# A change to a kernel

A Trainium2 kernel in raw Bass. Each change is traced through the code before it is run; then its result is given, and at the end why.

## The inputs

From the reference program:

~~~python
kernel_name = 'mk_xattn_ffn_d4_seqx_r8_4c4521'
~~~

The reference program's inputs, by name, type and shape:

~~~text
x: float32 [16, 56, 128]
ctx_1024: float32 [16, 1500, 128]
fside_1x16xSxS2_0: float32 [1, 16, 56, 1500]
mask_Bx1x1xS2_ff0: float32 [16, 1, 1, 1500]
L0_xattn_Wq: float32 [128, 128]
L0_xattn_bq: float32 [128]
L0_xattn_Wkv: float32 [128, 256]
L0_xattn_bkv: float32 [256]
L0_xattn_Wo: float32 [128, 128]
L0_xattn_bo: float32 [128]
L0_ffn_ln1_w: float32 [2, 128]
L0_ffn_ln1_b: float32 [2, 128]
L0_ffn_ln2_w: float32 [2, 128]
L0_ffn_ln2_b: float32 [2, 128]
L0_ffn_wq: float32 [2, 128, 128]
L0_ffn_wk: float32 [2, 128, 128]
L0_ffn_wv: float32 [2, 128, 128]
L0_ffn_wo: float32 [2, 128, 128]
L0_ffn_bq: float32 [2, 128]
L0_ffn_bk: float32 [2, 128]
L0_ffn_bv: float32 [2, 128]
L0_ffn_bo: float32 [2, 128]
L0_ffn_gate_w: float32 [2, 128, 8]
L0_ffn_gate_b: float32 [2, 8]
L0_ffn_e_w1: float32 [2, 8, 128, 512]
L0_ffn_e_b1: float32 [2, 8, 512]
L0_ffn_e_w2: float32 [2, 8, 512, 128]
L0_ffn_e_b2: float32 [2, 8, 128]
L1_xattn_ln_m_g: float32 [128]
L1_xattn_ln_m_b: float32 [128]
L1_xattn_ln_l_g: float32 [128]
L1_xattn_ln_l_b: float32 [128]
L1_xattn_Wq: float32 [128, 1024]
L1_xattn_Wkv: float32 [128, 2048]
L1_xattn_Wout: float32 [1024, 128]
L1_ffn_W1: float32 [512, 128]
L1_ffn_b1: float32 [512]
L1_ffn_W2: float32 [128, 512]
L1_ffn_b2: float32 [128]
L2_ffn_gate_w: float32 [128, 8]
L2_ffn_w1: float32 [8, 128, 512]
L2_ffn_w2: float32 [8, 512, 128]
L3_xattn_Wq: float32 [128, 1024]
L3_xattn_Wk: float32 [128, 1024]
L3_xattn_Wv: float32 [128, 1024]
L3_xattn_Wo: float32 [1024, 128]
L3_ffn_W_in: float32 [21840, 128]
L3_ffn_b_in: float32 [21840]
L3_ffn_W_out: float32 [128, 21840]
~~~

## The kernel

This version passes the check below. Parts that the changes do not touch are left out, as marked.

~~~python
from contextlib import ExitStack
import concourse.bass as bass
from concourse import mybir
F32 = mybir.dt.float32
F32R = mybir.dt.float32r
U32 = mybir.dt.uint32
ALU = mybir.AluOpType
ACT = mybir.ActivationFunctionType
X = mybir.AxisListType.X
B, S, D, SK = 16, 56, 128, 1500
H = 16
PAIRS, TP = B // 2, 2 * S
TOK = B * S
HALF = TOK // 2
HQ = H * S
KT = 125
# ... lines 17 to 21 left out
DMA = 16
class Signals:
    def __init__(self, nc, stage):
        self.nc, self.stage, self.stack, self.by_name = nc, stage, ExitStack(), {}
# ... lines 26 to 31 left out
        self.nc, self.dram = nc, dram
# ... lines 33 to 35 left out
    def stage(self, name):
        if self.old is not None:
            self.old.stack.close()
        self.old, self.now = self.now, Signals(self.nc, f"s{self.count}_{name}")
        self.count += 1
        return self.now
    def clear_old(self, eng):
        if self.old is not None:
            for sem in self.old.by_name.values():
                eng.sem_clear(sem)
# ... lines 46 to 57 left out
def alloc(c, stack):
    def sb(name, shape, dt=F32):
        return stack.enter_context(c.nc.sbuf_tensor(f"sb{c.count}_{name}", shape, dt))
    return sb
def stage_load(c):
    nc, d, sg = c.nc, c.dram, c.stage("load")
    with nc.Block() as block:
        @block.sync
        def _(sp):
            sp.dma_start(c.x[:], d["x"].rearrange("(t p) d -> p t d", p=TP)).then_inc(sg["loaded"], DMA)
            sp.dma_start(c.ident[:], d["ident"]).then_inc(sg["loaded"], DMA)
            sp.dma_start(c.ones[:], d["ones"]).then_inc(sg["loaded"], DMA)
            sp.wait_ge(sg["loaded"], 3 * DMA)
def stage_norm(c, src, dst, dst_t=None, affine=None):
    nc, d, sg = c.nc, c.dram, c.stage("norm")
    ps = c.ps
    with ExitStack() as st:
        sb = alloc(c, st)
# ... lines 76 to 83 left out
            def _(sp):
                c.clear_old(sp)
                if affine:
                    for n, name in enumerate(affine):
                        sp.dma_start(gb[:, n, :], name).then_inc(sg["affine_loaded"], DMA)
                    sp.wait_ge(sg["affine_loaded"], 2 * DMA)
# ... lines 90 to 114 left out
            def _(act):
                act.wait_ge(sg["var_ready"], 1)
                act.activation(std[:], var[:], ACT.Sqrt).then_inc(sg["std_ready"], 1)
            if dst_t is not None:
                @block.tensor
                def _(pe):
                    pe.wait_ge(sg["dst_ready"], 1)
                    for t in range(PAIRS):
                        last = pe.transpose(ps[:, t // 4, (t % 4) * TP:(t % 4 + 1) * TP], dst[:, t, :],
                                            c.ident[0:TP, 0:TP])
                    last.then_inc(sg["transposed"], 1)
def stage_fold(c, name, hd, zt, n_out, biased):
    nc, d, sg = c.nc, c.dram, c.stage("fold")
    ps = c.ps
    with ExitStack() as st:
        sb = alloc(c, st)
        w = {k: sb(f"{k}_{name}", [hd, H, D]) for k in ("wqT", "wkT", "wvT", "wo")}
        m = sb(f"m_{name}", [D, H, D])
        qk = sb(f"qk_{name}", [D, B, H, S])
# ... lines 134 to 208 left out
def stage_context_norm(c):
    nc, d, sg = c.nc, c.dram, c.stage("ctxnorm")
    ps = c.ps
    NT = SK // KT
    with ExitStack() as st:
        sb = alloc(c, st)
        raw = sb("cn_raw", [KT, 2, NT, D])
# ... lines 216 to 223 left out
        scale = sb("cn_scale", [KT, 2, NT])
# ... lines 225 to 228 left out
        with nc.Block() as block:
# ... lines 230 to 286 left out
            def _(act):
# ... lines 288 to 291 left out
                def pair(i, final):
                    for j in range(2):
                        act.wait_ge(sg["shift"], i * 2 + (j + 1))
                        act.wait_ge(sg[f"rows_stored_{j}"], i * DMA + DMA)
                        for t in range(NT):
                            last = act.activation(z[:, j, t, :], raw[:, j, t, :], ACT.Identity,
                                                  scale=scale[:, j, t:t + 1], bias=shift[:, j, t:t + 1])
# ... lines 299 to 303 left out
                        for q in range(4):
                            act.wait_ge(sg["transposed"], i * 8 + (4 * j + q + 1))
                            act.activation(zt[:, j, q * 375:(q + 1) * 375], ps[:, 4 * j + q, 0:375], ACT.Identity,
                                           scale=gb[:, 0:1], bias=gb[:, 1:2]).then_inc(sg["zt_ready"], 1)
# ... lines 308 to 320 left out
def stage_attention(c, name, n_in, scale, own_keys, side):
    nc, d, sg = c.nc, c.dram, c.stage(name)
    ps = c.ps
    widths = [KT] * (SK // KT) + ([S] if own_keys else [])
    NT = len(widths)
    NK = sum(widths)
    NKP = KT * NT
    chunks = [(k, 500) for k in range(0, SK, 500)] + ([(SK, S)] if own_keys else [])
    NC = len(chunks)
# ... lines 330 to 332 left out
    S_BANK, U_BANK, A_BANK = 0, 4, 6
    ctx_rows = d["ctx1"] if own_keys else d["ctx"]
    ctx_cols = d["ctx1T"] if own_keys else d["ctxT"]
# ... lines 336 to 338 left out
    def use_of(i, j, u):
        return i * PAIR_USES + (CH + 1 + j * (5 + CH) + u)
    def bank_of(j, u):
        return A_BANK + (CH + 1 + j * (5 + CH) + u) % 2
# ... lines 343 to 346 left out
    def spread(first):
# ... lines 348 to 354 left out
    def slot_of(j, k):
        return S_BANK + 2 * ((j * NT + k) % 2)
# ... lines 357 to 362 left out
    with ExitStack() as st:
        sb = alloc(c, st)
        ct = sb("ct", [D, NK])
        ct_hi = [sb(f"ct_hi{j}", [D, NKP], F32R) for j in range(2)]
        ct_lo = [sb(f"ct_lo{j}", [D, NKP], F32R) for j in range(2)]
        cn = [sb(f"cn{j}", [KT, NT, D]) for j in range(2)]
        qf = sb("qf", [D, HQ])
        q_hi = [sb(f"q_hi{j}", [D, HQ], F32R) for j in range(2)]
        q_lo = [sb(f"q_lo{j}", [D, HQ], F32R) for j in range(2)]
        part_max = sb("part_max", [TP, H // 2, NC])
# ... lines 373 to 376 left out
        negsel = sb("negsel", [16, H // 2, TP])
# ... lines 378 to 381 left out
        u_norm = sb("u_norm", [D, H, TP])
        y_sb = sb("y_sb", [TP, D])
        if side:
            side_rows = sb("side_rows", [TP, H // 2, SK])
            side_cols = sb("side_cols", [KT, NT, HQ])
            mask_rows = sb("mask_rows", [D, SK], F32R)
# ... lines 388 to 396 left out
        with nc.Block() as block:
            @block.sync
            def _(sp):
                c.clear_old(sp)
                sp.dma_start(negsel[:], d["negsel"]).then_inc(sg["constants"], DMA)
                def load_t(n):
                    sp.dma_start(ct[:], ctx_cols[n]).then_inc(sg["t_loaded"], DMA)
                    sp.dma_start(qf[:], d["qk"][n]).then_inc(sg["t_loaded"], DMA)
                def load_n(n, j):
# ... lines 406 to 448 left out
            def _(pe):
                pe.sem_inc(sg["p_applied"], P_BUFS)
                pe.sem_inc(sg["a_full"], GRANTED)
                pe.sem_inc(sg["a_read"], GRANTED)
                for what in ("u_read", "sum_full", "p_ready", "u_made") + (("side_added",) if side else ()):
                    pe.sem_inc(sg[what], 1)
                def maxima(i, j, u, nj, hp, m):
                    k0, kn = chunks[m]
# ... lines 457 to 462 left out
                    last.then_inc(sg["a_full"], 1)
                def turn_maxima(i, j, u, n):
                    pe.wait_ge(sg["max_parts_ready"], n + 1)
                    pe.wait_ge(sg["a_read"], use_of(i, j, u - 1))
                    pe.transpose(ps[0:16, bank_of(j, u), 0:TP], max_parts[:], c.ident[0:TP, 0:TP]).then_inc(sg["a_full"], 1)
                def score(i, j, k, first, a):
                    n = batch(i, j)
                    if a == 0:
                        if k == 0:
                            pe.wait_ge(sg["parts_made"], n + 1)
                        if not (first and j == 0 and k < 2):
                            pe.wait_ge(sg["side_added"] if side else sg["p_ready"], n * NT + k)
# ... lines 475 to 480 left out
                    if k == 0 and a == 0:
                        pe.wait_ge(sg["a_read"], use_of(i, j, GRANTED if first and j == 0 else 0))
# ... lines 483 to 485 left out
                def apply(i, j, k, a):
                    n = batch(i, j)
                    kn = widths[k]
# ... lines 489 to 493 left out
                    last = pe.matmul(ps[:, U_BANK + a, 0:HALF], cn[j][0:kn, k, :],
                                     p_buf[buf_of(j, k)][0:kn, a * HALF:(a + 1) * HALF],
                                     start=(k == 0), stop=(k == NT - 1))
                    if a == 1:
                        last.then_inc(sg["p_applied"], 1)
                def total(i, j, n):
                    pe.wait_ge(sg["p_summed"], n * NT + P_BUFS)
                    pe.wait_ge(sg["a_read"], use_of(i, j, 0))
                    for a in range(2):
                        pe.matmul(ps[:, bank_of(j, a), 0:HALF], c.ones[0:KT, :], p_sum[:, a * HALF:(a + 1) * HALF],
                                  start=True, stop=True).then_inc(sg["a_full"], 1)
# ... lines 505 to 515 stand in the diff
                    pe.wait_ge(sg["constants"], (2 if side else 1) * DMA)
                    pe.wait_ge(sg["rows_loaded_0"], N_LOADS * DMA)
                    for u, (hp, m) in enumerate(todo):
                        maxima(0, 0, u + GRANTED - (CH + 1), 0, hp, m)
                    turn_maxima(0, 0, CH + GRANTED - (CH + 1), 0)
                def pair(i, first, final):
                    for j in range(2):
                        n = batch(i, j)
                        start, ahead = first and j == 0, not (final and j == 1)
                        for k in range(NT):
# ... lines 526 to 530 left out
                            score(i, j, k, first, 0)
                            if k == Y_AT and j == 0 and not first:
                                project(i)
                            if ahead and k == min(plan[j]):
                                pe.wait_ge(sg["high_made"], n + 2)
                                pe.wait_ge(sg["a_read"], use_of(i, j, first_chunk(j)))
                                if side:
# ... lines 538 to 555 left out
                def epilogue():
                    for a in range(2):
                        apply(PAIRS - 1, 1, NT - 1, a)
                    pe.wait_ge(sg["a_read"], use_of(PAIRS - 1, 1, 2))
                    pe.sem_inc(sg["a_full"], CH + 1)
                    pe.sem_inc(sg["a_read"], CH + 1)
# ... lines 562 to 565 left out
            def _(act):
# ... lines 567 to 585 left out
                def pair(i, first, final):
                    for j in range(2):
                        n = batch(i, j)
                        start, ahead = first and j == 0, not (final and j == 1)
                        for k in range(NT):
                            kn = widths[k]
# ... lines 592 to 614 left out
            def _(pool):
                pool.sem_inc(sg["p_summed"], P_BUFS)
                def pair(i, first, final):
                    for j in range(2):
                        n = batch(i, j)
                        for k in range(1, NT):
                            kn = widths[k]
# ... lines 622 to 634 left out
            def _(dve):
# ... lines 636 to 638 left out
                def split_q_low(n, j):
                    dve.tensor_tensor(q_lo[j][:], qf[:], q_hi[j][:].bitcast(F32), ALU.subtract).then_inc(
                        sg["parts_made"], 1)
                def read_maxima(i, j, u, hp, m):
                    k0, kn = chunks[m]
                    bank = bank_of(j, u)
                    dve.wait_ge(sg["a_full"], use_of(i, j, u + 1))
                    if side:
                        dve.wait_ge(sg["a_read"], use_of(i, j, u))
                        dve.sem_inc(sg["chunk_seen"], 1)
                        dve.tensor_tensor_reduce(scratch[:, 0:kn], ps[0:TP, bank, 0:kn], side_rows[:, hp, k0:k0 + kn],
                                                 1.0, -3.0e38, ALU.add, ALU.max,
                                                 part_max[:, hp, m:m + 1]).then_inc(sg["a_read"], 1)
                    else:
                        dve.tensor_reduce(part_max[:, hp, m:m + 1], ps[0:TP, bank, 0:kn], X, ALU.max).then_inc(
                            sg["a_read"], 1)
                def finish_maxima(i, j, u, n, nj):
                    dve.wait_ge(sg["a_read"], use_of(i, j, u))
                    dve.tensor_reduce(row_max[:], part_max[:], X, ALU.max).then_inc(sg["row_max"], 1)
# ... lines 658 to 661 left out
                    dve.tensor_tensor(max_parts[:, H // 2:H], row_max[:], max_hi[:].bitcast(F32),
                                      ALU.subtract).then_inc(sg["max_parts_ready"], 1)
                    bank = bank_of(j, u)
                    dve.wait_ge(sg["a_full"], use_of(i, j, u + 1))
                    dve.tensor_tensor(neg_max[nj][0:16, :].rearrange("p (a c) -> p a c", a=H // 2),
                                      ps[0:16, bank:bank + 1, 0:TP].to_broadcast([16, H // 2, TP]), negsel[:],
                                      ALU.mult).then_inc(sg["a_read"], 1)
                def invert(i, j, n, quarter):
                    if quarter == 0:
                        dve.wait_ge(sg["a_read"], use_of(i, j, 2))
                    cols = slice(quarter * HQ // 4, (quarter + 1) * HQ // 4)
                    dve.reciprocal(recip[:, cols], recip[:, cols]).then_inc(sg["inverted"], 1)
                def normalise(j, n):
                    dve.wait_ge(sg["inverted"], n * 4)
                    dve.wait_ge(sg["u_read"], n + 1)
                    u = u_norm[:, :, (1 - j) * S:(2 - j) * S]
                    dve.tensor_tensor(u, u, recip[:].rearrange("p (h q) -> p h q", q=S), ALU.mult).then_inc(
# ... lines 679 to 688 stand in the diff
                            dve.memset(ct_hi[j][:, NK:NKP].bitcast(F32), 0.0)
                            dve.memset(ct_lo[j][:, NK:NKP].bitcast(F32), 0.0)
                    for j in range(2):
                        dve.memset(neg_max[j][:].bitcast(F32), 0.0)
                    if side:
                        dve.memset(mask_rows[:].bitcast(F32), 0.0)
                    dve.memset(ones_r[:].bitcast(F32), 1.0).then_inc(sg["ones_made"], 1)
                    dve.wait_ge(sg["ones_made"], 1)
                    split_low(0, 0)
                    split_q_low(0, 0)
                    dve.wait_ge(sg["constants"], (2 if side else 1) * DMA)
                    for u, (hp, m) in enumerate(todo):
                        read_maxima(0, 0, u + GRANTED - (CH + 1), hp, m)
                    finish_maxima(0, 0, CH + GRANTED - (CH + 1), 0, 0)
                    if side:
                        dve.wait_ge(sg["side_cols_loaded"], DMA)
                def pair(i, first, final):
                    for j in range(2):
                        n = batch(i, j)
                        start, ahead = first and j == 0, not (final and j == 1)
                        for k in range(NT):
# ... lines 710 to 715 left out
                            if side:
# ... lines 717 to 719 left out
                                src = ps[0:KT, slot_of(j, k):slot_of(j, k) + 2, :]
                                dve.tensor_tensor(two(p_buf[buf_of(j, k)][:]), halves(src), two(side_cols[:, k, :]),
                                                  ALU.add).then_inc(sg["side_added"], 1)
                            if k in (1, 2) and not start:
                                invert(i, j, n, 2 * k - 2)
                                invert(i, j, n, 2 * k - 1)
                            if k == NORM_AT:
                                if not start:
                                    normalise(j, n)
# ... lines 729 to 731 left out
                                split_q_low(n + 1, 1 - j)
                            for u, chunk in coming:
                                read_maxima(i, j, u, *chunk)
                            if k == NT - 1 and ahead:
                                finish_maxima(i, j, first_chunk(j) + CH, n + 1, 1 - j)
                def epilogue():
                    for quarter in range(4):
                        invert(PAIRS, 0, B, quarter)
# ... lines 740 to 745 stand in the diff
        @block.sync
        def _(sp):
            c.clear_old(sp)
            sp.dma_start(y[:], d["y"].rearrange("t p d -> p t d")).then_inc(sg["y_loaded"], DMA)
            sp.wait_ge(sg["y_loaded"], DMA)
        @block.vector
        def _(dve):
            dve.wait_ge(sg["y_loaded"], DMA)
            dve.tensor_tensor(c.x[:], c.x[:], y[:], ALU.add).then_inc(sg["x_added"], 1)
            if biased:
                dve.wait_ge(sg["x_added"], 1)
                dve.tensor_tensor(c.x[:], c.x[:], c.ybias[:].unsqueeze(1).to_broadcast([TP, PAIRS, D]),
                                  ALU.add).then_inc(sg["x_added"], 1)
def stage_store(c):
    nc, d, sg = c.nc, c.dram, c.stage("store")
    with nc.Block() as block:
        @block.sync
        def _(sp):
            c.clear_old(sp)
            sp.dma_start(d["out"].rearrange("(t p) d -> p t d", p=TP), c.x[:]).then_inc(sg["stored"], DMA)
            sp.wait_ge(sg["stored"], DMA)
def stage_own_keys(c, z, zt):
    nc, d, sg = c.nc, c.dram, c.stage("own")
    with nc.Block() as block:
        @block.sync
        def _(sp):
            c.clear_old(sp)
            for j in range(2):
                rows = d["ctx1"][:, SK:SK + S, :].rearrange("(t j) q d -> j q t d", j=2)
                sp.dma_start(rows[j], z[j * S:(j + 1) * S, :, :]).then_inc(sg["stored"], DMA)
            sp.dma_start(d["ctx1T"][:, :, SK:SK + S].rearrange("b p q -> p b q"),
                         zt[:].rearrange("p (b q) -> p b q", q=S)).then_inc(sg["stored"], DMA)
            sp.wait_ge(sg["stored"], 3 * DMA)
def stage_qkv(c, layer, zt, q_t, k_t, v_ext, wo, wo_bias):
    nc, d, sg = c.nc, c.dram, c.stage("qkv")
    ps = c.ps
    with ExitStack() as st:
        sb = alloc(c, st)
# ... lines 784 to 788 left out
            def _(sp):
                c.clear_old(sp)
                for k in ("wq", "wk", "wv"):
                    sp.dma_start(w[k][:], d[f"f0_{k}"][layer]).then_inc(sg["weights"], DMA)
                sp.dma_start(wo[:], d["f0_wo"][layer]).then_inc(sg["weights"], DMA)
                sp.dma_start(bqk[:], d["f0_bqk"][layer]).then_inc(sg["weights"], DMA)
                sp.dma_start(bvo[:], d["f0_bvo"][layer:layer + 1]).then_inc(sg["weights"], DMA)
# ... lines 796 to 811 left out
            def _(act):
                act.wait_ge(sg["weights"], 6 * DMA)
                act.wait_ge(sg["qk_product"], 1)
                act.activation(two(q_t[:]), halves(ps[:, 0:2, :]), ACT.Identity, bias=bqk[:, 0:1]).then_inc(sg["q_ready"], 1)
                act.wait_ge(sg["qk_product"], 2)
                act.activation(two(k_t[:]), halves(ps[:, 2:4, :]), ACT.Identity, bias=bqk[:, 1:2]).then_inc(sg["k_ready"], 1)
# ... lines 818 to 826 left out
def stage_self_attention(c, r, q_t, k_t, v_ext, wo, wo_bias):
    nc, d, sg = c.nc, c.dram, c.stage("self")
    ps = c.ps
    S_BANK, T_BANK, O_BANK, Y_BANK = 0, 4, 6, 7
    G = 4
    with ExitStack() as st:
        sb = alloc(c, st)
# ... lines 834 to 851 left out
        with nc.Block() as block:
            @block.sync
            def _(sp):
                c.clear_old(sp)
                sp.dma_start(head_of[:], d["head_of"]).then_inc(sg["masks"], DMA)
                sp.dma_start(causal[:], d["causal"]).then_inc(sg["masks"], DMA)
# ... lines 858 to 867 left out
            def _(pe):
# ... lines 869 to 889 left out
                def project(n):
                    pe.wait_ge(sg["o_t_ready"], n)
                    pe.matmul(ps[0:TP, Y_BANK, D:2 * D], o_t[:], wo[:], start=True, stop=True).then_inc(
                        sg["y_product"], 1)
# ... lines 894 to 940 left out
            def _(dve):
                def mask(n):
# ... lines 943 to 963 left out
                def add_y(n, i):
                    dve.wait_ge(sg["y_product"], n)
                    rt = r[:, bass.ts(i, 1), :]
                    dve.tensor_tensor(rt, rt, ps[0:TP, Y_BANK:Y_BANK + 1, D:2 * D], ALU.add).then_inc(
                        sg["y_added_or_start"], 1)
# ... lines 969 to 985 left out
    nc, d, sg = c.nc, c.dram, c.stage("top2")
    ps = c.ps
    with ExitStack() as st:
        sb = alloc(c, st)
# ... lines 990 to 1004 left out
            def _(sp):
                c.clear_old(sp)
                sp.dma_start(gw[:], gate_w).then_inc(sg["weights"], DMA)
                sp.dma_start(gb[:], gate_b).then_inc(sg["weights"], DMA)
                sp.dma_start(earlier[:], d["earlier"]).then_inc(sg["weights"], DMA)
# ... lines 1010 to 1020 left out
            def _(act):
                act.wait_ge(sg["less_max"], 1)
                act.activation(ex[:], ex[:], ACT.Exp).then_inc(sg["exp_done"], 1)
# ... lines 1024 to 1051 left out
    nc, d, sg = c.nc, c.dram, c.stage("cap")
    ps = c.ps
    with ExitStack() as st:
        sb = alloc(c, st)
        gw = sb("gw", [D, E])
        same = sb("same", [TP, TP])
        before = sb("before", [TP, TP])
# ... lines 1059 to 1069 left out
            def _(sp):
                c.clear_old(sp)
                sp.dma_start(gw[:], d["f2_gate_w"]).then_inc(sg["weights"], DMA)
                sp.dma_start(same[:], d["same"]).then_inc(sg["weights"], DMA)
                sp.dma_start(before[:], d["before"]).then_inc(sg["weights"], DMA)
# ... lines 1075 to 1089 left out
            def _(act):
                act.wait_ge(sg["less_max"], 1)
                act.activation(pr[:], pr[:], ACT.Exp).then_inc(sg["exp_done"], 1)
# ... lines 1093 to 1127 left out
def stage_experts(c, ht, acc, cw, w1, w2, b1=None, b2=None):
    nc, d, sg = c.nc, c.dram, c.stage("experts")
    ps = c.ps
    F = DFF // 128
    with ExitStack() as st:
        sb = alloc(c, st)
# ... lines 1134 to 1140 left out
        UP, DOWN = 0, 4
# ... lines 1142 to 1244 left out
    nc, sg = c.nc, c.stage("add")
    with nc.Block() as block:
        @block.sync
        def _(sp):
            c.clear_old(sp)
        @block.vector
        def _(dve):
            dve.tensor_tensor(dst[:], dst[:], src[:], ALU.add).then_inc(sg["added"], 1)
# ... lines 1253 to 1255 left out
        sb = alloc(c, st)
# ... lines 1257 to 1274 left out
def layer1_ffn(c):
    with ExitStack() as st:
        sb = alloc(c, st)
# ... lines 1278 to 1280 left out
        nc, d, sg = c.nc, c.dram, c.stage("ternary")
        ps = c.ps
# ... lines 1283 to 1290 left out
        with nc.Block() as block:
            @block.sync
            def _(sp):
                c.clear_old(sp)
                sp.dma_start(w[0][:], d["f1_w1T"]).then_inc(sg["weights"], DMA)
                sp.dma_start(w[1][:], d["f1_w2T"].rearrange("p f d -> p (f d)")).then_inc(sg["weights"], DMA)
                sp.dma_start(b1[:], d["f1_b1"]).then_inc(sg["weights"], DMA)
                sp.dma_start(b2[:], d["f1_b2"]).then_inc(sg["weights"], DMA)
# ... lines 1299 to 1340 left out
            def _(act):
                act.wait_ge(sg["weights"], 4 * DMA)
                for f in range(F):
                    act.wait_ge(sg["up_full"], f + 1)
                    bank = 2 * (f % 3)
                    act.activation(two(g[:, f, :]), halves(ps[:, bank:bank + 2, :]), ACT.Gelu,
                                   bias=b1[:, f:f + 1]).then_inc(sg["gelu_done"], 1)
def layer2_attention(c):
    with ExitStack() as st:
        sb = alloc(c, st)
# ... lines 1351 to 1353 left out
        nc, d, sg = c.nc, c.dram, c.stage("a2")
        ps = c.ps
# ... lines 1356 to 1362 left out
        def slot(bank, t, n=TP):
# ... lines 1364 to 1366 left out
            def _(sp):
                c.clear_old(sp)
                sp.dma_start(k_rows[:], d["own_rows"]).then_inc(sg["loaded"], DMA)
                sp.dma_start(k_cols[:], d["own_cols"]).then_inc(sg["loaded"], DMA)
                sp.dma_start(causal[:], d["causal"]).then_inc(sg["loaded"], DMA)
# ... lines 1372 to 1387 left out
            def _(act):
                act.wait_ge(sg["less_max"], 1)
                act.activation(sc[:], sc[:], ACT.Exp).then_inc(sg["exp_done"], 1)
                act.wait_ge(sg["p_turned"], 1)
                act.activation(p_t[:].rearrange("p (a t) k -> p a (t k)", a=2), ps[0:TP, 2:4, 0:HALF], ACT.Copy).then_inc(
                    sg["p_t_ready"], 1)
# ... lines 1394 to 1417 left out
        sb = alloc(c, st)
# ... lines 1419 to 1425 left out
    nc, d, sg = c.nc, c.dram, c.stage("mask")
    with ExitStack() as st:
        sb = alloc(c, st)
# ... lines 1429 to 1433 left out
            def _(sp):
                c.clear_old(sp)
                sp.dma_start(m[:], d["mask"]).then_inc(sg["loaded"], DMA)
                sp.wait_ge(sg["low"], 1)
                sp.dma_start(d["mask_parts"][:, 0, :], hi[:].bitcast(F32)).then_inc(sg["stored"], DMA)
                sp.dma_start(d["mask_parts"][:, 1, :], lo[:].bitcast(F32)).then_inc(sg["stored"], DMA)
                sp.wait_ge(sg["stored"], 2 * DMA)
            @block.vector
            def _(dve):
                dve.wait_ge(sg["loaded"], DMA)
                dve.tensor_copy(hi[:], m[:]).then_inc(sg["high"], 1)
                dve.wait_ge(sg["high"], 1)
                dve.tensor_tensor(lo[:], m[:], hi[:].bitcast(F32), ALU.subtract).then_inc(sg["low"], 1)
# ... lines 1447 to 1451 left out
        sb = alloc(c, st)
        z = sb("z", [TP, PAIRS, D])
        stage_norm(c, c.x, z)
        nc, d, sg = c.nc, c.dram, c.stage("tree")
# ... lines 1456 to 1476 left out
            def _(sp):
                c.clear_old(sp)
                sp.dma_start(platform[:], d["platform"]).then_inc(sg["constants"], DMA)
                sp.dma_start(fan_less[:], d["fan_less"]).then_inc(sg["constants"], DMA)
# ... lines 1481 to 1572 left out
def program(nc, d):
    with ExitStack() as st:
        c = Core(nc, d)
        sb = alloc(c, st)
        c.x = sb("x", [TP, PAIRS, D])
        c.ident = sb("ident", [128, 128])
        c.ones = sb("ones", [128, 128])
        c.ybias = sb("ybias", [TP, D])
        c.ps = st.enter_context(nc.psum_tensor("ps", [128, 8, 512], F32))
        stage_load(c)
        def attend(name, hd, scale, latents=False, side=False):
            with ExitStack() as inner:
                n_prod = alloc(c, inner)(f"n_{name}", [D, H, D])
                with ExitStack() as prep:
                    z = alloc(c, prep)(f"z_{name}", [TP, PAIRS, D])
                    zt = alloc(c, prep)(f"zt_{name}", [D, TOK])
                    if latents:
                        stage_norm(c, c.x, z, None)
                        stage_norm(c, z, z, zt, affine=(d["ln_l_g"], d["ln_l_b"]))
                        stage_own_keys(c, z, zt)
# ... lines 1593 to 1600 stand in the diff
        if LAST >= 3:
            stage_context_norm(c)
            attend("a1", 64, 64 ** -0.5, latents=True)
        if LAST >= 4:
            layer1_ffn(c)
        if LAST >= 5:
            layer2_attention(c)
        if LAST >= 6:
            layer2_ffn(c)
        if LAST >= 7:
            stage_mask(c)
            attend("a3", 64, 1.0, side=True)
# ... lines 1613 to 1615 left out
def kernel(**a):
# ... lines 1617 to 1629 left out
    ctx = a["ctx_1024"]
# ... lines 1631 to 1654 left out
    side = a["fside_1x16xSxS2_0"]
    put("side_rows", side.reshape(H // 2, TP, SK).transpose(1, 0, 2))
    put("side_cols", side.reshape(HQ, SK // KT, KT).transpose(2, 1, 0))
    mask = a["mask_Bx1x1xS2_ff0"].reshape(B, SK)
# ... lines 1659 to 1678 left out
    own = ctx[:, :S, :]
# ... lines 1680 to 1693 left out
    before = same & (r[None, :] < r[:, None])
# ... lines 1695 to 1703 left out
    dram = {k: nc.dram_tensor(k, v.shape, _mybir.dt.from_np(v.dtype), kind="ExternalInput").ap() for k, v in ins.items()}
    dram["qk"] = nc.dram_tensor("qk", (B, D, HQ), F32, kind="Internal").ap()
    dram["y"] = nc.dram_tensor("y", (PAIRS, TP, D), F32, kind="Internal").ap()
    dram["ctx1"] = nc.dram_tensor("ctx1", (B, SK + S, D), F32, kind="Internal").ap()
    dram["ctx1T"] = nc.dram_tensor("ctx1T", (B, D, SK + S), F32, kind="Internal").ap()
    dram["mask_parts"] = nc.dram_tensor("mask_parts", (B, 2, SK), F32, kind="Internal").ap()
    dram["out"] = nc.dram_tensor("out", (TOK, D), F32, kind="ExternalOutput").ap()
# ... lines 1711 to 1713 left out
~~~

## The check

Each version is built for the chip and then run in the instruction-level simulator with its race detector on. The run must end, and the outputs must be finite and agree with the reference within bounds. A version can fail by a data race, a semaphore race, a deadlock, NaN or inf, wrong values, a read of memory that it has not written, or a refusal by the build. The simulator fills memory that was never written with NaN and refuses most reads of bytes that still belong to an earlier tile.

## Change 1, to the kernel above

~~~diff
--- before.py
+++ after.py
@@ -505,11 +505,10 @@
                 def project(i):
                     pe.wait_ge(sg["u_made"], i * 2 + 1)
                     pe.wait_ge(sg["a_read"], use_of(i, 0, 2))
-                    for a in range(2):
-                        for h in range(H):
-                            last = pe.matmul(ps[0:TP, bank_of(0, 2 + a), 0:64], u_norm[:, h, :],
-                                             n_in[:, h, a * 64:(a + 1) * 64], start=(h == 0), stop=(h == H - 1))
-                        last.then_inc(sg["a_full"], 1)
+                    for h in range(H):
+                        last = pe.matmul(ps[0:TP, bank_of(0, 2), 0:D], u_norm[:, h, :], n_in[:, h, :],
+                                         start=(h == 0), stop=(h == H - 1))
+                    last.then_inc(sg["a_full"], 2)
                 def prologue():
                     pe.wait_ge(sg["high_made"], 1)
                     pe.wait_ge(sg["ones_made"], 1)
@@ -679,10 +678,8 @@
                         sg["u_made"], 1)
                 def read_y(i):
                     dve.wait_ge(sg["y_sb_free"], i)
-                    for a in range(2):
-                        dve.wait_ge(sg["a_full"], use_of(i, 0, 3 + a))
-                        dve.tensor_copy(y_sb[:, a * 64:(a + 1) * 64], ps[0:TP, bank_of(0, 2 + a), 0:64]).then_inc(
-                            sg["a_read"], 1)
+                    dve.wait_ge(sg["a_full"], use_of(i, 0, 4))
+                    dve.tensor_copy(y_sb[:], ps[0:TP, bank_of(0, 2), 0:D]).then_inc(sg["a_read"], 2)
                 def prologue():
                     for j in range(2):
                         if NKP > NK:
@@ -740,6 +737,352 @@
                     normalise(0, B)
                     read_y(PAIRS)
                 emit(dve, prologue, pair, epilogue)
+def stage_row_attention(c, name, n_in, scale, own_keys, side):
+    nc, d, sg = c.nc, c.dram, c.stage(name)
+    ps = c.ps
+    NK = SK + (S if own_keys else 0)
+    NT = -(-NK // KT)
+    NKP = NT * KT
+    chunks = [(0, 390), (390, 390), (780, 388), (1168, 388)] if own_keys else [(0, 500), (500, 500), (1000, 500)]
+    NC = len(chunks)
+    pieces = [(0, 4), (4, 8), (8, NT)]
+    NP = len(pieces)
+    R = 4
+    GROUPS = 2 * B
+    AHEAD = 2
+    BEHIND = 2
+    P_SLOTS, T_BUFS = 8, 3
+    SCORE_BANK, SCORE_BANKS = 0, 3
+    TURN_BANK, U_BANK, MISC_BANK = 3, 5, 7
+    QW = R * TP
+    ctx_rows = d["ctx1"] if own_keys else d["ctx"]
+    ctx_cols = d["ctx1T"] if own_keys else d["ctxT"]
+    LOADS_N = 2 if own_keys else 1
+    def chunks_at(s):
+        g, k = divmod(s + AHEAD + NT, NT)
+        if 0 <= g < GROUPS:
+            for ci in range(R * NC):
+                if ci * NT // (R * NC) == k:
+                    yield g, ci // NC, ci % NC
+    def pieces_at(s):
+        for g in (s // NT, s // NT + 1, s // NT + 2):
+            for r in range(R):
+                for j in range(NP):
+                    last_chunk = (r * NC + NC - 1) * NT // (R * NC)
+                    if 0 <= g < GROUPS and (g - 1) * NT - AHEAD + last_chunk + 1 + j == s:
+                        yield g, r, j
+    def chunk_no(g, r, m):
+        return (g * R + r) * NC + m
+    def piece_no(g, r, j):
+        return (g * R + r) * NP + j
+    def piece_cols(j):
+        return pieces[j][0] * KT, min(pieces[j][1] * KT, NK)
+    def exps_of_tile(g, k):
+        j = next(j for j in range(NP) if k < pieces[j][1])
+        return max(piece_no(g, r, jj) for r in range(R) for jj in range(j + 1)) + 1 if j == NP - 1 else \
+            piece_no(g, R - 1, j) + 1
+    def score_start(g):
+        return (g - 1) * NT - AHEAD
+    FIRST, LAST_SLOT = score_start(0), GROUPS * NT + BEHIND + 6
+    def split_t_at(s):
+        for n in range(B):
+            at = (FIRST, -4)[n] if n < 2 else score_start(2 * n - 2) + 4
+            if n == 0 and s == FIRST:
+                for m in range(NC + 1):
+                    yield n, m
+            elif n and 0 <= s - at < NC + 1:
+                yield n, s - at
+    with ExitStack() as st:
+        sb = alloc(c, st)
+        ct_hi = [sb(f"ct_hi{j}", [D, NK], F32R) for j in range(2)]
+        ct_lo = [sb(f"ct_lo{j}", [D, NK], F32R) for j in range(2)]
+        q_hi = [sb(f"q_hi{j}", [D, HQ], F32R) for j in range(2)]
+        q_lo = [sb(f"q_lo{j}", [D, HQ], F32R) for j in range(2)]
+        cn = [sb(f"cn{j}", [KT, NT, D]) for j in range(2)]
+        raw = sb("raw", [D, NT * D])
+        p = [sb(f"p{u}", [TP, NKP]) for u in range(P_SLOTS)]
+        pt = [sb(f"pt{b}", [KT, QW]) for b in range(T_BUFS)]
+        part_max = sb("part_max", [TP, P_SLOTS, NC])
+        less_max = sb("less_max", [TP, P_SLOTS])
+        part_sum = sb("part_sum", [TP, 2, R, NP])
+        total = sb("total", [TP, R])
+        inverse = sb("inverse", [TP, R])
+        select = sb("select", [R, R, TP])
+        spread = sb("spread", [D, QW])
+        minus = sb("minus", [D, D])
+        scaled = [sb(f"scaled{b}", [D, QW]) for b in range(2)]
+        u_norm = sb("u_norm", [D, H, TP])
+        if side:
+            side_rows = sb("side_rows", [TP, H // 2, SK])
+            mask_rows = sb("mask_rows", [TP, SK])
+        else:
+            zeros = sb("zeros", [TP, 390])
+        def block_of(g, r):
+            return (g % 2) * R + r
+        def slot_of(g, r):
+            return (g * R + r) % P_SLOTS
+        with nc.Block() as block:
+            @block.sync
+            def _(sp):
+                c.clear_old(sp)
+                def load_t(n):
+                    j = n % 2
+                    if n >= 2:
+                        sp.wait_ge(sg["scored"], chunk_no(2 * n - 2, 0, 0))
+                        sp.wait_ge(sg["t_low"], (NC + 1) * (n - 1))
+                    sp.dma_start(q_lo[j][:].bitcast(F32), d["qk"][n]).then_inc(sg[f"q_loaded_{j}"], DMA)
+                    if n:
+                        sp.wait_ge(sg["t_low"], (NC + 1) * n)
+                    sp.dma_start(raw[:, 0:NK], ctx_cols[n]).then_inc(sg["t_loaded"], DMA)
+                def load_n(n):
+                    j = n % 2
+                    if n >= 2:
+                        sp.wait_ge(sg["applied"], (2 * n - 2) * NT)
+                    sp.dma_start(cn[j][:, 0:SK // KT, :],
+                                 ctx_rows[n, 0:SK, :].rearrange("(t p) d -> p t d", p=KT)).then_inc(
+                        sg[f"n_loaded_{j}"], DMA)
+                    if own_keys:
+                        if n == 0:
+                            sp.wait_ge(sg["cleared"], 1)
+                        sp.dma_start(cn[j][0:S, NT - 1, :], ctx_rows[n, SK:SK + S, :]).then_inc(
+                            sg[f"n_loaded_{j}"], DMA)
+                def load_mask(n):
+                    if n:
+                        sp.wait_ge(sg["biased"], piece_no(2 * n, 0, 0))
+                    sp.dma_start(mask_rows[:], d["mask"][n:n + 1, :].to_broadcast([TP, SK])).then_inc(
+                        sg["mask_loaded"], DMA)
+                load_t(0)
+                if side:
+                    load_mask(0)
+                    for hp in range(H // 2):
+                        sp.dma_start(side_rows[:, hp, :], d["side_rows"][:, hp, :]).then_inc(sg[f"side_{hp}"], DMA)
+                        if hp == 2:
+                            sp.dma_start(select[:], d["negsel"][0:R, 0:R, :]).then_inc(sg["constants"], DMA)
+                            load_n(0)
+                            load_t(1)
+                else:
+                    sp.dma_start(select[:], d["negsel"][0:R, 0:R, :]).then_inc(sg["constants"], DMA)
+                    load_n(0)
+                    load_t(1)
+                load_n(1)
+                if side:
+                    load_mask(1)
+                for n in range(2, B):
+                    load_t(n)
+                    load_n(n)
+                    if side:
+                        load_mask(n)
+            @block.tensor
+            def _(pe):
+                def score(g, r, m):
+                    n, q = g // 2, chunk_no(g, r, m)
+                    j, bank = n % 2, SCORE_BANK + q % SCORE_BANKS
+                    if g % 2 == 0 and r == 0:
+                        pe.wait_ge(sg["t_high"], (NC + 1) * n + m + 2)
+                        pe.wait_ge(sg["t_low"], (NC + 1) * n + m + 2)
+                    if q >= SCORE_BANKS:
+                        pe.wait_ge(sg["seen"], q - SCORE_BANKS + 1)
+                    k0, kn = chunks[m]
+                    out = ps[0:TP, bank, 0:kn]
+                    rows = slice(block_of(g, r) * TP, (block_of(g, r) + 1) * TP)
+                    pe.matmul(out, q_hi[j][:, rows], ct_hi[j][:, k0:k0 + kn], start=True, stop=False)
+                    pe.matmul(out, q_lo[j][:, rows], ct_hi[j][:, k0:k0 + kn], start=False, stop=False)
+                    pe.matmul(out, q_hi[j][:, rows], ct_lo[j][:, k0:k0 + kn], start=False, stop=True).then_inc(
+                        sg["scored"], 1)
+                def turn(s):
+                    g, k = divmod(s, NT)
+                    pe.wait_ge(sg["exp_done"], exps_of_tile(g, k))
+                    if s >= 2:
+                        pe.wait_ge(sg["pt_ready"], s - 1)
+                    for r in range(R):
+                        last = pe.transpose(ps[0:KT, TURN_BANK + s % 2, r * TP:(r + 1) * TP],
+                                            p[slot_of(g, r)][:, k * KT:(k + 1) * KT], c.ident[0:TP, 0:TP])
+                    last.then_inc(sg["turned"], 1)
+                def apply(s):
+                    g, k = divmod(s, NT)
+                    j, b = (g // 2) % 2, s % T_BUFS
+                    if k == 0:
+                        if g % 2 == 0:
+                            pe.wait_ge(sg[f"n_loaded_{j}"], LOADS_N * DMA * (g // 4 + 1))
+                        if g >= 2:
+                            pe.wait_ge(sg["u_made"], g - 1)
+                    pe.wait_ge(sg["pt_ready"], s + 1)
+                    pe.matmul(ps[:, U_BANK + g % 2, 0:QW], cn[j][:, k, :], pt[b][:], start=(k == 0),
+                              stop=(k == NT - 1)).then_inc(sg["applied"], 1)
+                def turn_inverse(g):
+                    pe.wait_ge(sg["inverted"], g + 1)
+                    if g % 4 == 0 and g:
+                        pe.wait_ge(sg["y_read"], g // 4)
+                    elif g:
+                        pe.wait_ge(sg["scaled_ready"], g)
+                    pe.transpose(ps[0:R, MISC_BANK, 0:TP], inverse[:], c.ident[0:TP, 0:TP]).then_inc(
+                        sg["inverse_turned"], 1)
+                def spread_inverse(g):
+                    pe.wait_ge(sg["spread_ready"], g + 1)
+                    pe.matmul(ps[:, MISC_BANK, 0:QW], minus[:], spread[:], start=True, stop=True).then_inc(
+                        sg["inverse_spread"], 1)
+                def project(t):
+                    pe.wait_ge(sg["u_made"], 4 * t + 4)
+                    pe.wait_ge(sg["scaled_ready"], 4 * t + 4)
+                    for h in range(H):
+                        last = pe.matmul(ps[0:TP, MISC_BANK, 0:D], u_norm[:, h, :], n_in[:, h, :],
+                                         start=(h == 0), stop=(h == H - 1))
+                    last.then_inc(sg["y_product"], 1)
+                for s in range(FIRST, LAST_SLOT):
+                    g, k = divmod(s, NT)
+                    if 0 <= s < GROUPS * NT:
+                        turn(s)
+                    for x in chunks_at(s):
+                        score(*x)
+                    if 0 <= s - BEHIND < GROUPS * NT:
+                        apply(s - BEHIND)
+                    if k == 3 and g >= 4 and g % 4 == 0:
+                        project(g // 4 - 1)
+                    if 0 <= g < GROUPS and k == 5:
+                        turn_inverse(g)
+                    if 0 <= g < GROUPS and k == 7:
+                        spread_inverse(g)
+            @block.scalar
+            def _(act):
+                def split_t(n, m):
+                    j = n % 2
+                    if m == 0:
+                        act.wait_ge(sg["t_loaded"], DMA * (n + 1))
+                        act.wait_ge(sg[f"q_loaded_{j}"], DMA * (n // 2 + 1))
+                        if n >= 2:
+                            act.wait_ge(sg["scored"], chunk_no(2 * n - 2, 0, 0))
+                        act.activation(q_hi[j][:], q_lo[j][:].bitcast(F32), ACT.Copy).then_inc(sg["t_high"], 1)
+                    else:
+                        k0, kn = chunks[m - 1]
+                        act.activation(ct_hi[j][:, k0:k0 + kn], raw[:, k0:k0 + kn], ACT.Copy).then_inc(sg["t_high"], 1)
+                def copy_turned(s):
+                    b = s % T_BUFS
+                    act.wait_ge(sg["turned"], s + 1)
+                    if s >= T_BUFS:
+                        act.wait_ge(sg["applied"], s - T_BUFS + 1)
+                    act.activation(pt[b][:], ps[0:KT, TURN_BANK + s % 2, 0:QW], ACT.Copy).then_inc(sg["pt_ready"], 1)
+                def exponent(g, r, j):
+                    u = slot_of(g, r)
+                    act.wait_ge(sg["max_ready"], g * R + r + 1)
+                    k0, k1 = piece_cols(j)
+                    act.activation(p[u][:, k0:k1], p[u][:, k0:k1], ACT.Exp, bias=less_max[:, u:u + 1],
+                                   accum_out=part_sum[:, g % 2, r, j:j + 1]).then_inc(sg["exp_done"], 1)
+                def copy_scaled(g):
+                    act.wait_ge(sg["inverse_spread"], g + 1)
+                    if g >= 2:
+                        act.wait_ge(sg["u_made"], g - 1)
+                    act.activation(scaled[g % 2][:], ps[:, MISC_BANK, 0:QW], ACT.Copy).then_inc(sg["scaled_ready"], 1)
+                for s in range(FIRST, LAST_SLOT):
+                    g, k = divmod(s, NT)
+                    for x in split_t_at(s):
+                        split_t(*x)
+                    if 0 <= s < GROUPS * NT:
+                        copy_turned(s)
+                    for x in pieces_at(s):
+                        exponent(*x)
+                    if 0 <= g < GROUPS and k == 8:
+                        copy_scaled(g)
+            if side:
+                @block.gpsimd
+                def _(pool):
+                    for g in range(GROUPS):
+                        n = g // 2
+                        for r in range(R):
+                            hp = block_of(g, r)
+                            for j in range(NP):
+                                if r == 0 and j == 0 and g % 2 == 0:
+                                    pool.wait_ge(sg["mask_loaded"], DMA * (n + 1))
+                                if n == 0 and j == 0:
+                                    pool.wait_ge(sg[f"side_{hp}"], DMA)
+                                if g >= 2:
+                                    pool.wait_ge(sg["turned"], (g - 2) * NT + pieces[j][1])
+                                k0, k1 = piece_cols(j)
+                                pool.tensor_tensor(p[slot_of(g, r)][:, k0:k1], side_rows[:, hp, k0:k1],
+                                                   mask_rows[:, k0:k1], ALU.add).then_inc(sg["biased"], 1)
+            @block.vector
+            def _(dve):
+                def split_t(n, m):
+                    j = n % 2
+                    dve.wait_ge(sg["t_high"], (NC + 1) * n + m + 1)
+                    if m == 0:
+                        dve.tensor_tensor(q_lo[j][:], q_lo[j][:].bitcast(F32), q_hi[j][:].bitcast(F32),
+                                          ALU.subtract).then_inc(sg["t_low"], 1)
+                    else:
+                        k0, kn = chunks[m - 1]
+                        dve.tensor_tensor(ct_lo[j][:, k0:k0 + kn], raw[:, k0:k0 + kn],
+                                          ct_hi[j][:, k0:k0 + kn].bitcast(F32), ALU.subtract).then_inc(sg["t_low"], 1)
+                def maximum(g, r, m):
+                    q, u = chunk_no(g, r, m), slot_of(g, r)
+                    k0, kn = chunks[m]
+                    dve.wait_ge(sg["scored"], q + 1)
+                    if side:
+                        dve.wait_ge(sg["biased"], piece_no(g, r, m) + 1)
+                        added = p[u][:, k0:k0 + kn]
+                    else:
+                        if g >= 2:
+                            dve.wait_ge(sg["turned"], (g - 2) * NT + min(-(-(k0 + kn) // KT), NT))
+                        added = zeros[:, 0:kn]
+                    dve.tensor_tensor_reduce(p[u][:, k0:k0 + kn], ps[0:TP, SCORE_BANK + q % SCORE_BANKS, 0:kn], added,
+                                             scale, -3.0e38, ALU.add, ALU.max,
+                                             part_max[:, u, m:m + 1]).then_inc(sg["seen"], 1)
+                    if m == NC - 1:
+                        dve.wait_ge(sg["seen"], q + 1)
+                        dve.tensor_reduce(less_max[:, u:u + 1], part_max[:, u, :], X, ALU.max, negate=True).then_inc(
+                            sg["max_ready"], 1)
+                def invert(g):
+                    dve.wait_ge(sg["exp_done"], piece_no(g, R - 1, NP - 1) + 1)
+                    if g:
+                        dve.wait_ge(sg["inverted"], g)
+                    dve.tensor_reduce(total[:], part_sum[:, g % 2, :, :], X, ALU.add).then_inc(sg["totalled"], 1)
+                    dve.wait_ge(sg["totalled"], g + 1)
+                    if g:
+                        dve.wait_ge(sg["inverse_turned"], g)
+                    dve.reciprocal(inverse[:], total[:]).then_inc(sg["inverted"], 1)
+                def make_spread(g):
+                    dve.wait_ge(sg["inverse_turned"], g + 1)
+                    dve.tensor_tensor(spread[0:R, :].rearrange("p (a c) -> p a c", a=R),
+                                      ps[0:R, MISC_BANK:MISC_BANK + 1, 0:TP].to_broadcast([R, R, TP]), select[:],
+                                      ALU.mult).then_inc(sg["spread_ready"], 1)
+                def normalise(g):
+                    dve.wait_ge(sg["applied"], (g + 1) * NT)
+                    dve.wait_ge(sg["scaled_ready"], g + 1)
+                    if g >= 4 and g % 4 == 0:
+                        dve.wait_ge(sg["y_product"], g // 4)
+                    half, own = (g // 2) % 2, (g % 2) * 2 * R
+                    dve.tensor_tensor(u_norm[:, own:own + 2 * R, half * S:(half + 1) * S],
+                                      ps[:, U_BANK + g % 2, 0:QW].rearrange("p (h q) -> p h q", q=S),
+                                      scaled[g % 2][:].rearrange("p (h q) -> p h q", q=S), ALU.mult).then_inc(
+                        sg["u_made"], 1)
+                def add_y(t):
+                    dve.wait_ge(sg["y_product"], t + 1)
+                    dve.tensor_tensor(c.x[:, t, :], c.x[:, t, :], ps[0:TP, MISC_BANK, 0:D], ALU.add).then_inc(
+                        sg["y_read"], 1)
+                for j in range(2):
+                    if own_keys:
+                        dve.memset(cn[j][:, NT - 1, :], 0.0)
+                if own_keys:
+                    for u in range(P_SLOTS):
+                        dve.memset(p[u][:, NK:NKP], 0.0)
+                if not side:
+                    dve.memset(zeros[:], 0.0)
+                dve.memset(spread[:], 0.0)
+                dve.memset(minus[:], -1.0).then_inc(sg["cleared"], 1)
+                dve.wait_ge(sg["cleared"], 1)
+                dve.wait_ge(sg["constants"], DMA)
+                for s in range(FIRST, LAST_SLOT):
+                    g, k = divmod(s, NT)
+                    for x in split_t_at(s):
+                        split_t(*x)
+                    for x in chunks_at(s):
+                        maximum(*x)
+                    if k == 2 and 1 <= g <= GROUPS:
+                        normalise(g - 1)
+                    if k == 4 and g >= 4 and g % 4 == 0:
+                        add_y(g // 4 - 1)
+                    if 0 <= g < GROUPS and k == 3:
+                        invert(g)
+                    if 0 <= g < GROUPS and k == 6:
+                        make_spread(g)
 def stage_add_y(c, biased):
     nc, d, sg = c.nc, c.dram, c.stage("addy")
     with nc.sbuf_tensor(f"y_all{c.count}", [TP, PAIRS, D], F32) as y, nc.Block() as block:
@@ -1593,8 +1936,12 @@
                     else:
                         stage_norm(c, c.x, z, zt)
                     stage_fold(c, name, hd, zt, n_prod, biased=(name == "a0"))
-                stage_attention(c, name, n_prod, scale, latents, side)
-            stage_add_y(c, biased=(name == "a0"))
+                if name == "a0":
+                    stage_attention(c, name, n_prod, scale, latents, side)
+                else:
+                    stage_row_attention(c, name, n_prod, scale, latents, side)
+            if name == "a0":
+                stage_add_y(c, biased=True)
         attend("a0", D // H, (D // H) ** -0.5)
         if LAST >= 2:
             layer0_ffn(c)
~~~

### Trace

1. Hunk by hunk.
- `project` in `stage_attention`: two 64-column products in two A banks become one 128-column product in `bank_of(0, 2)`, with `a_full` +2.
- `read_y`: one wait at `use_of(i, 0, 4)`, one copy, `a_read` +2.
- New `stage_row_attention`: its own SBUF tiles, PSUM banks 0-2 scores, 3-4 turns, 5-6 U, 7 misc, and about 35 semaphores.
- `attend`: a1 and a3 use it; `stage_add_y` stays only for a0.

2. A-bank protocol: is bank use still safe? `project` waits `a_read >= use_of(i,0,2)`, so uses 0 and 1 are read. The product is 128 fp32 in one 2 KiB bank. Use 4 shares that bank parity, and its writer needs `a_read` at `use_of(3)`. The count jumps from 2 to 4 only after the single copy, so it cannot pass early. Use 3's bank stays idle. `y_sb[:]` is fully written. An increment of 2 on an engine instruction is unusual; the Trainium skill says compute semaphores go by 1, without stating a refusal. Slight doubt remains.

3. SBUF for a3: ct 24000, q 14336, cn 12288, raw 6144, p 48000, pt 5376, small 256, select/spread/minus 4096, scaled 3584, u_norm 7168, side_rows 48000, mask_rows 6000. This gives 179248 bytes; x, ident, ones, ybias and n_prod add 13824, making 193072 against about 212992. a1 has 52000 for p and no side tiles, so it is smaller. It fits.

4. Shapes in a1: NK=1556, NT=13, NKP=1625, chunks end at 1168+388=1556. Who writes p columns 1556..1624, read by the turn at k=12? `dve.memset(p[u][:, NK:NKP], 0.0)`, ordered ahead through `cleared`, `max_ready` and `exp_done`. cn rows 56..124 of tile 12 come from the memset, and rows 0..55 from the DMA behind `sp.wait_ge(sg["cleared"], 1)`. `raw` has 1664 ≥ 1556 columns, and in a3 1536 ≥ 1500.

5. Do `exp_done` counts equal piece order? a3: last chunks sit at offsets 2, 5, 8, 11, so pieces run at 3-5, 6-8, 9-11, 12-14, and the next group at 15. a1: last chunks 2, 5, 8, 12; pieces 3-5, 6-8, 9-11, 13-15; next group at 16. The order is strictly `piece_no`. `turn(gNT)` needs piece (g,3,0), issued at slot gNT-2 in both cases. Piece (g,3,2) is at gNT, before tile k=8. Counts hold.

6. Reuse of p: slot (4g+r)%8 recurs at g+2. In a3 the pool waits `turned >= (g-2)*NT + pieces[j][1]`; in a1 DVE waits for ceil(end/125), 4, 7, 10, 13. Could that hang? a1 chunk (2,0,3) is at slot 13 and needs `turned` 13, produced by the turn of slot 12. a3 (2,0,2) is at slot 12 and needs 12, from slot 11. No cycle. `less_max[u]` is overwritten only after those waits, hence after the earlier exponentials that feed the turns.

7. Score banks: q waits `seen >= q-2`, so maximum q-3 has been read from the same bank. Batch splits: n=0 at FIRST, n=1 from slot -4, n=2 from NT+2. `load_t(2)` waits for `scored` 8*NC, reached before slot NT-2. Then q_lo is reloaded, with `t_low` covering DVE's old reads. q_hi is overwritten after act's own `scored` wait, and ct_lo after `t_high`. The raw reload waits `t_low >= (NC+1)*n`. Last trip n=15: split at 27NT+2, scores of g=30 from 29NT-2. It holds.

8. SP order as a deadlock source: `constants` is issued before `load_t(1)`, so DVE can produce the `t_low` it waits for. `load_mask(1)` needs `biased` 24, groups 0 and 1, whose side rows are already issued. `load_mask(2)` needs 48, so `turned` 24 at slot 23; `load_t(3)` is needed only at slot 3NT+2. `load_n(3)` needs applied 4NT, at slot 4NT+1, well before use at 6NT+2. No cycle. Shared DMA semaphores: each next load on `t_loaded`, `mask_loaded` or `n_loaded_j` follows the consumer's earlier wait.

9. Turns and apply: `turn(s)` waits `pt_ready >= s-1`, freeing bank 3+s%2. `pt` has 3 buffers and the copy waits `applied >= s-2`; apply(s-3) is at PE slot s-1. U bank g%2 waits `u_made >= g-1`, the normalise of g-2.

10. Misc bank, group 4: project(0) at k=3 waits `u_made` 4 and `scaled_ready` 4; add_y at k=4; turn_inverse at k=5 waits `y_read` 1; make_spread k=6; spread_inverse k=7; copy_scaled k=8. Each writer waits for the preceding reader. `spread` is rewritten after `inverse_turned` g+1, which PE passes only after `scaled_ready` g, directly or through `y_read`. `scaled[g%2]` waits normalise(g-2).

11. `part_sum[g%2]`: does exp(g) overtake invert(g-2)? Act has passed `inverse_spread >= g-1` in copy_scaled(g-2), which follows that inversion. `total` and `inverse` have their own waits.

12. Values: `tensor_tensor_reduce` gets `scale` in a1 with zeros added, so scaling before or after the add is equal; a3 is called with 1.0. The exponent then has bias -max and no scale. Whether the maximum is taken over the scaled output is the builder's definition, and the natural one. `select` is the 4x4 corner of `negsel`; its contents are left out, but the old use as negated selector implies -δ, and `minus` restores the sign. Heads: own = 0 or 8, half = batch parity, and project t takes groups 4t..4t+3 into `c.x[:, t, :]`.

13. End: LAST_SLOT = 32NT+8, so apply finishes at slot 32NT+1, normalise(31) at k=2, project(7) at k=3, add_y(7) at k=4. All run. a1 and a3 lose only the unbiased add, now done in place.

14. Operand legality: pool reads only SBUF; each DVE instruction has one PSUM tensor; 448 columns fit a bank; DMA touches no PSUM. The bitcast load into q_lo is followed by a DVE write in F32R before PE reads it.

15. Forecast: no fault found. The riskiest new access is the in-place reuse of p across two groups, closed by the `turned` waits. Residual doubt lies in the +2 increment and the scale semantics. A pass is expected.

Verdict before the run: it passes the check (chance of passing: 83 in 100).

### Result

The version passed the check. It also gave the right result on a Trainium2 chip.

## Why change 1 passed

A near version failed with a semaphore race:

~~~text
SemaphoreRace: Activation (I-12891) waits for semaphore $153 s24_a1_t_loaded >= 32, which can be met by SP (I-6915) (incremented it to 16), SP (I-6916) (incremented it to 32) and also by SP (I-6916) (incremented it to 32), SP (I-6921) (incremented it to 48): on hardware the wait may pass after either.
~~~

From that version to this one:

~~~diff
--- before.py
+++ after.py
@@ -831,5 +831,5 @@
                         sp.wait_ge(sg["scored"], chunk_no(2 * n - 2, 0, 0))
                         sp.wait_ge(sg["t_low"], (NC + 1) * (n - 1))
-                    sp.dma_start(q_lo[j][:].bitcast(F32), d["qk"][n]).then_inc(sg["t_loaded"], DMA)
+                    sp.dma_start(q_lo[j][:].bitcast(F32), d["qk"][n]).then_inc(sg[f"q_loaded_{j}"], DMA)
                     if n:
                         sp.wait_ge(sg["t_low"], (NC + 1) * n)
@@ -948,5 +948,6 @@
                     j = n % 2
                     if m == 0:
-                        act.wait_ge(sg["t_loaded"], 2 * DMA * (n + 1))
+                        act.wait_ge(sg["t_loaded"], DMA * (n + 1))
+                        act.wait_ge(sg[f"q_loaded_{j}"], DMA * (n // 2 + 1))
                         if n >= 2:
                             act.wait_ge(sg["scored"], chunk_no(2 * n - 2, 0, 0))
~~~

The rule comes from the code, the message and the Trainium skill's DMA page: DMAs in flight that share a semaphore can fill each other's count, so a value names a load only if no later load can supply it.

In the near version the q and `raw` loads both raised `t_loaded`. `load_t(1)` issues its q load with no wait, since `if n >= 2` skips it. For batch 0, Activation's wait for 32 could be met by the first two SP increments (16, 32), or by the second and a third (I-6916, then I-6921 to 48). The third is likely batch 1's q load; the message does not name the transfers. `raw` or q of batch 0 could then be read before it had landed.

Here `raw` alone raises `t_loaded`, and each later `raw` load waits for `sp.wait_ge(sg["t_low"], (NC + 1) * n)`. With NC = 4 that is 5 for n = 1, which needs batch 0's splits, hence Activation's wait for 16, to be over. The q loads raise `q_loaded_{j}`. The next load of the same parity waits for `(NC + 1) * (n - 1)`, 5 at n = 2, so batch 0's q wait is past. The early q load of batch 1 raises only `q_loaded_1`.

The trace in hindsight. The forecast was right. Step 8 came nearest, with `t_loaded` among the loads that follow "the consumer's earlier wait". It never named `q_loaded_{j}` or noticed that `load_t(1)` issues its q load unguarded, so the main risk was only half closed. Step 14 is false in "each DVE instruction has one PSUM tensor": the memsets, splits and `reciprocal` have none; at most one holds. Step 2 rested on the left-out waits of `maxima`, step 12 on the left-out contents of `negsel` and on a guess about where the maximum is taken. The pass settles its doubts for this version: the +2 increment is accepted, and the scale and selector give right values.

To carry over. When a change lets several DMA loads raise one semaphore, check for each wait whether a later load is ordered neither after that wait nor after the loads that it counts, above all in the first trips where an `if n` or `if n >= 2` skips the guard; a load ordered after neither needs such an order, its own semaphore, or a wait that counts it too, as the waits for `LOADS_N * DMA` on `n_loaded_j` do for their two loads.
